# A change to a kernel

A Trainium2 kernel in raw Bass. Each change is traced through the code before it is run; then its result is given, and at the end why.

## The inputs

From the reference program:

~~~python
kernel_name = 'mk_conv_seq_d4_conv_nchw512_r4_ee6c19'
~~~

The reference program's inputs, by name, type and shape:

~~~text
x: float32 [16, 128, 32, 32]
L0_conv_qkv_w: float32 [384, 128]
L0_conv_qkv_b: float32 [384]
L0_conv_proj_w: float32 [128, 128]
L0_conv_proj_b: float32 [128]
L1_conv_s_B: float32 [4, 128, 32, 32]
L2_conv_pre_g: float32 [128]
L2_conv_pre_b: float32 [128]
L2_conv_norm_g: float32 [128]
L2_conv_norm_b: float32 [128]
L2_conv_post_g: float32 [128]
L2_conv_post_b: float32 [128]
L2_conv_pos_emb: float32 [1, 128, 32, 32]
L2_conv_wq: float32 [128, 128]
L2_conv_wk: float32 [128, 128]
L2_conv_wv: float32 [128, 128]
L2_conv_wq0: float32 [64, 128]
L2_conv_wq1: float32 [64, 128]
L2_conv_wk0: float32 [64, 128]
L2_conv_wk1: float32 [64, 128]
L2_conv_wv0: float32 [64, 128]
L2_conv_wv1: float32 [64, 128]
L2_conv_sa_w1: float32 [16, 128, 1, 1]
L2_conv_sa_b1: float32 [16]
L2_conv_sa_w2: float32 [16, 16, 3, 3]
L2_conv_sa_b2: float32 [16]
L2_conv_sa_w3: float32 [1, 16, 1, 1]
L2_conv_sa_b3: float32 [1]
L2_conv_ff_w1: float32 [128, 256]
L2_conv_ff_b1: float32 [128]
L2_conv_ff_w2: float32 [128, 128]
L2_conv_ff_b2: float32 [128]
L2_conv_out_w: float32 [128, 128]
L2_conv_out_b: float32 [128]
L3_conv_Wq: float32 [16, 128]
L3_conv_bq: float32 [16]
L3_conv_Wk: float32 [16, 128]
L3_conv_bk: float32 [16]
L3_conv_Wv: float32 [128, 128]
L3_conv_bv: float32 [128]
L3_conv_gamma: float32 [1]
~~~

## The kernel

This version passes the check below. Parts that the changes do not touch are left out, as marked.

~~~python
from contextlib import ExitStack
import numpy as np
import concourse.bass as bass
from concourse import mybir
F32, BF16 = mybir.dt.float32, mybir.dt.bfloat16
ACT, ALU, AX = mybir.ActivationFunctionType, mybir.AluOpType, mybir.AxisListType
P = 128
NB = 16
SIDE = 32
N = SIDE * SIDE
KC = N // P
HEADS, HD = 8, P // 8
# ... lines 13 to 44 left out
        self.kind, self.heads, self.first, self.width = kind, heads, first, width
        self.narrow = width == 32
class Plan:
    def __init__(self, groups, proj, order):
        self.groups, self.proj, self.order = groups, proj, order
# ... lines 50 to 52 left out
        self.mixed = self.d_group is not None
# ... lines 54 to 68 left out
        return [("qk", b, t) for t in range(2 * self.tiles)] + [("split", b)]
# ... lines 70 to 81 left out
    def make_steps(self, g, ahead, far, maxes):
        last = g == len(self.groups) - 1
        if self.single:
# ... lines 85 to 87 left out
            qk = [("load", 2)], self.qk_steps(2) if far else []
# ... lines 89 to 114 left out
    def image(self, tail, ahead, far=True):
# ... lines 116 to 154 left out
    def bank_of(self, section, i):
        bank = i % BANKS
        fills = lambda steps: len(range(bank, len(self.banked(steps)), BANKS))
        pro, first, usual, nearly, last = (fills(x) for x in (self.prologue, self.first, self.usual, self.nearly, self.last))
        now = i // BANKS + 1
        where, p = section
        if where == "prologue":
            return bank, 0, now
        if where == "loop":
            return bank, 2 * usual, pro + first + (p - 1) * usual + now
        if where == "peeled" and p < NB - 1:
            return bank, 0, pro + (first + (p - 1) * usual if p else 0) + now
        before_last = pro + first + (NB - 3) * usual + nearly
        return bank, 0, before_last + (last if where == "epilogue" else 0) + now
    def half_before(self, u):
        halves = 2 * self.units
# ... lines 171 to 196 left out
def attention(nc, tag, plan, shared, W, x_in, xe_in, res_in, out, scratch, scale_q, bias, final):
    G = plan.groups
    zero, ident, ones, pick = (shared[n] for n in ("zero", "ident", "ones", "pick"))
    S = bool(plan.s_groups)
    D, WIDE, narrow = plan.d_heads, plan.wide_heads, any(g.narrow for g in G)
    s_heads = sum(G[g].heads for g in plan.s_groups)
    rows_q = HD * s_heads
    with ExitStack() as ctx:
        sb = lambda name, shape, dt: ctx.enter_context(nc.sbuf_tensor(f"{tag}_{name}", shape, dt))
        sem = lambda name: nc.alloc_semaphore(f"{tag}_{name}")
# ... lines 207 to 210 left out
        xin = sb("xin", [P, N], F32)
        xe = sb("xe", [P, N], F32) if xe_in is not None else xin
        if S:
            qkf = sb("qkf", [P, plan.tiles, N], F32)
# ... lines 215 to 220 left out
        if D:
            dq = [[sb(f"dqk{w}{p}", [65, D, N], F32) for p in range(1)] * 2 for w in range(2)]
            turned = sb("turned", [P, P], F32)
# ... lines 224 to 237 left out
        x_loaded = sem("x_loaded")
# ... lines 239 to 268 left out
        n_g = len(G)
# ... lines 270 to 272 left out
        n_loads = 2 if xe_in is not None else 1
# ... lines 274 to 361 left out
        def _(pe):
            half_of = lambda t, half: t[:, 512 * half:512 * half + 512]
            def do(step, image, bank):
# ... lines 365 to 374 left out
                    nc.tensor.matmul(dst[split_rows, :], W["qk"][t // 2], half_of(xin, t % 2), start=True, stop=True).then_inc(full, 1)
# ... lines 376 to 401 left out
                if kind == "scores":
                    g, kc, h = step[2:]
                    u = plan.unit(g, kc, h)
                    if (kc, h) == (0, 0):
                        if G[g].kind == "S":
                            n_s = len(plan.s_groups)
# ... lines 408 to 470 left out
        def _(act):
            def do(step, image, bank):
                kind, b = step[0], image.plus(step[1])
                p = b.parity
                if kind == "qk":
# ... lines 476 to 481 left out
                    src, how = bk[bank[0]][split_rows, :], dict(bias=bias["qk"][w], scale=scale_q if w == 0 else 1.0)
# ... lines 483 to 487 left out
                if kind == "dqk":
                    w, h, half = step[2:]
                    act.wait_ge(bank_full[bank[0]], bank[1])
                    nc.scalar.activation(dq[w][p][0:64, h, 512 * half:512 * half + 512], bk[bank[0]][0:64, :], ACT.Identity,
                                         bias=bias["dqk"][w], scale=bias["dscale"] if w == 0 else 1.0).then_inc(bank_free[bank[0]], 1)
# ... lines 493 to 524 left out
        def _(dve):
            def do(step, image, bank):
# ... lines 527 to 554 left out
                if kind == "turn":
                    g = step[2]
                    if G[g].kind == "S":
                        n_s = len(plan.s_groups)
# ... lines 559 to 584 left out
                if kind == "proj":
# ... lines 586 to 597 left out
                    else:
                        dve.wait_ge(norm_done, b.times(n_norm, half + 1))
                        nc.vector.tensor_scalar(osb[0][:, cut], osb[0][:, cut], bias["v"], bias["gamma"], ALU.add, ALU.mult).then_inc(y_step, 1)
                        dve.wait_ge(y_step, b.times(2, half + 1))
                        nc.vector.tensor_tensor(y[:, cut], osb[0][:, cut], res[:, cut], ALU.add).then_inc(y_ready, 1)
                    if final != "gamma":
# ... lines 604 to 613 left out
            if D:
                nc.vector.memset(dq[1][0][64:65, :, :], 1.0).then_inc(const_ready, 1)
            nc.vector.memset(negm[:, :], 0.0).then_inc(const_ready, 1)
# ... lines 617 to 623 stand in the diff
    def __init__(self, kind, n, first):
        self.kind, self.n, self.first = kind, n, first
# ... lines 626 to 629 left out
def timetable(groups):
    n_g = len(groups)
    size = SLOTS * n_g
    mixed = any(g.kind == "D" for g in groups)
    at = []
    add = lambda time, *step: at.append((time, len(at), step))
    SCORE, VALUES, PIECE, EVAC, SCORE2, MAXIMA, MAXIMA2 = 0.05, 0.2, 0.7, 0.38, 0.45, 0.6, 0.8
    begin = 1 if mixed else -5
    for b in range(NB):
        start = b * size
# ... lines 640 to 648 stand in the diff
        add(ahead + begin + 6.5, "stackstore", b)
        for i in range(6):
            add(ahead + begin + 8.5 + i, "stackload", b, i)
        for i in range(2):
            piece(ahead + (begin + 4 if mixed else 2) + i, "v", b, i)
        if mixed:
            for i in range(2):
                piece(ahead + begin + 6 + i, "vd", b, i)
            for i in range(4):
                piece(ahead + begin + 8 + i, "dqk", b, i // 2, i % 2)
            add(ahead + begin + 12, "dsplit", b)
        for g, group in enumerate(groups):
# ... lines 661 to 689 left out
        done = start + size + (13 if mixed else 9)
        for i in range(4):
            piece(done + i, "proj", b, i)
# ... lines 693 to 695 left out
def numbered(steps, **uses):
    n, out = 0, {}
    for step in steps:
        if step[0] in uses:
# ... lines 700 to 706 stand in the diff
    d_g = next((g for g, x in enumerate(groups) if x.kind == "D"), None)
    s_heads = sum(g.n for g in groups if g.kind == "S")
    steps = timetable(groups)
    st_n = numbered(steps, qk=1, dqk=1, score=2)
    mr_n = numbered(steps, bound=1, v=1, vd=1, pair=1, turn=1, dsum=1, proj=1)
# ... lines 712 to 716 left out
    for b in range(NB):
        for g, group in enumerate(groups):
            wides += 64
            wide_n[b, g] = wides
    with ExitStack() as ctx:
        sb = lambda name, shape, dt=F32: ctx.enter_context(nc.sbuf_tensor(f"{tag}_{name}", shape, dt))
        sem = lambda name: nc.alloc_semaphore(f"{tag}_{name}")
# ... lines 724 to 728 left out
        xin = sb("xin", [P, N])
        xe = sb("xe", [P, N]) if mixed else xin
        qkf = sb("qkf", [P, 2, N])
# ... lines 732 to 735 left out
        osb = [[sb(f"osb{p}{g}", [P, N]) for g in range(n_g)] for p in range(2)]
# ... lines 737 to 743 left out
        res = sb("res", [P, N]) if res_in is not None else None
        n_w = 4 if mixed else 2
# ... lines 746 to 756 stand in the diff
            vd = [sb(f"vd{p}", [P, KC, P]) for p in range(2)]
            dmax = sb("dmax", [P, N], F16)
            sel = sb("sel", [P, P], F16)
            esum = [sb(f"esum{half}", [P, N])[:, :] for half in range(2)]
# ... lines 761 to 767 stand in the diff
        neg_ready, top_ready, smax_ready = sem("neg_ready"), sem("top_ready"), sem("smax_ready")
        esum_done, pv_done, evacuated = sem("esum_done"), sem("pv_done"), sem("evacuated")
        sums_in, inverse_ready, inverse_stored = sem("sums_in"), sem("inverse_ready"), sem("inverse_stored")
# ... lines 771 to 776 stand in the diff
        bank_of = lambda n: st[(n - 1) % 3]
        slot_of = lambda n: mr[(n - 1) % 2]
        smax_n = lambda b, g: 64 * (number(b, g) + 1)
        last_score = lambda b, g: st_n["score", b, g, 1, KC - 1, groups[g].twos - 1]
        exp_of = lambda b, g, half, kc: st_n["score", b, g, half, kc, groups[g].twos - 1]
        last_max = lambda b, g: mr_n["pair", b, g, groups[g].twos - 1, KC - 1, 1]
        @block.sync
        def _(sp):
            if res is not None:
                sp.dma_start(res[:, :], res_in[0]).then_inc(res_loaded, 16)
            for step in steps:
                kind, b = step[:2]
                p = b % 2
                if kind == "load":
                    if b:
                        sp.wait_ge(mr_full, max(mr_n[kind, b - 1, 1] for kind in (("v", "vd") if mixed else ("v",))))
                        sp.wait_ge(st_full, max(st_n[kind, b - 1, 1, 1] for kind in (("qk", "dqk") if mixed else ("qk",))))
                    sp.dma_start(xin[:, :], x_in[b]).then_inc(x_loaded, 16)
                    if mixed:
                        sp.dma_start(xe[:, :], xe_in[b]).then_inc(x_loaded, 16)
                if kind == "residual" and res is not None and b < NB:
                    sp.wait_ge(mr_free, mr_n["proj", b - 1, 3])
                    sp.dma_start(res[:, :], res_in[b]).then_inc(res_loaded, 16)
                if kind == "stackstore":
                    if b:
                        sp.wait_ge(stack_ready, 192 * b)
                    for w in range(2):
                        sp.wait_ge(q_split, 2 * b + w + 1)
                        sp.dma_start(scratch["halves"][w].rearrange("t p n -> p t n"), parts[w][:, :, :]).then_inc(parts_stored, 16)
# ... lines 806 to 844 left out
                if kind == "invstore":
# ... lines 846 to 849 left out
                    if j > 1:
                        sp.wait_ge(wide_ready, wide_n[(j - 2) // n_g, (j - 2) % n_g])
                    dst = scratch["inverse"][j % 2][0:n // 8]
                    sp.dma_start(dst.rearrange("h (a c) -> (h a) c", c=n), inverse[j % 2][:, 0:n]).then_inc(inverse_stored, 16)
                if kind == "wide":
# ... lines 855 to 861 left out
                    if groups[g].kind == "S":
                        for h in range(n):
                            src = scratch["inverse"][j % 2][h:h + 1, :].to_broadcast([rows, N])
                            sp.dma_start(wide[width * h:width * h + rows, :], src).then_inc(wide_ready, 16)
                    else:
                        for half in range(2):
                            for h in range(n):
                                src = scratch["inverse"][j % 2][half:half + 1, 512 * h:512 * h + 512].to_broadcast([rows, 512])
                                sp.dma_start(wide[width * h:width * h + rows, 512 * half:512 * half + 512], src).then_inc(wide_ready, 16)
                if kind == "store":
                    sp.wait_ge(mr_free, mr_n["proj", b, 3])
# ... lines 873 to 875 left out
        def _(pool):
            nought = zero[:, 0:1].to_broadcast([P, N])
            def halves_of(src, dst, step, at, done):
# ... lines 879 to 904 stand in the diff
                        if b:
                            pool.wait_ge(parts_stored, 32 * b)
                        halves_of(qkf[:, w, :], parts[w], split_step, 2 * b + w + 1, q_split)
                if kind == "dsplit":
                    for w in range(2):
                        pool.wait_ge(st_free, st_n["dqk", b, w, 1])
                        if b > 1:
                            pool.wait_ge(st_full, last_score(b - 2, d_g))
                        halves_of(dqf[:, w, :], dparts[w][p], dsplit_step, 2 * b + w + 1, d_split)
                if kind == "esum":
                    g, half, kc = step[2:]
                    src, dst = flat(e[quad(b, g, half, kc) % 4][:, 0:2, :]), esum[half]
                    pool.wait_ge(st_free, exp_of(b, g, half, kc))
                    if kc == 0:
                        if b:
                            pool.wait_ge(mr_full, mr_n["dsum", b - 1, g])
# ... lines 921 to 924 left out
                if kind == "norm":
# ... lines 926 to 930 left out
                    nc.gpsimd.tensor_tensor(osb[p][g][:, :], osb[p][g][:, :], wide[:, :], ALU.mult).then_inc(norm_done, 1)
        @block.tensor
        def _(pe):
            pe.wait_ge(const_ready, 7 + 2 * mixed)
            for step in steps:
                kind, b = step[:2]
                p = b % 2
                if step in mr_n:
                    n = mr_n[step]
                    slot = slot_of(n)
                    if n > 2:
                        pe.wait_ge(mr_free, n - 2)
                if step in st_n:
                    n = st_n[step]
                    if n > 3:
                        pe.wait_ge(st_free, n - 3)
                if kind == "bound":
                    pe.wait_ge(wr_ready, b + 1)
                    nc.tensor.matmul(slot[:, 0, 0:n_w], ones[:, :], wr[:, :], start=True, stop=True).then_inc(mr_full, 1)
                if kind == "qk":
                    w, half = step[2:]
                    nc.tensor.matmul(bank_of(n), W["qk"][w], half_of(xin, half), start=True, stop=True).then_inc(st_full, 1)
                if kind == "dqk":
                    w, half = step[2:]
                    nc.tensor.matmul(bank_of(n), W["dqk"][w], half_of(xe if w == 0 else xin, half), start=True, stop=True).then_inc(st_full, 1)
                if kind in ("v", "vd"):
                    for c in range(4):
                        at = P * (4 * step[2] + c)
                        mm = nc.tensor.matmul(slot[:, 0, P * c:P * c + P], xin[:, at:at + P], W[kind], start=True, stop=True)
# ... lines 960 to 1005 left out
                if kind == "pv":
                    g, half, kc = step[2:]
                    width = groups[g].width
                    if kc == 0:
                        if half == 0:
                            pe.wait_ge(mr_free, mr_n["v" if width == 32 else "vd", b, 1])
# ... lines 1012 to 1014 left out
                    pe.wait_ge(st_free, exp_of(b, g, half, kc))
# ... lines 1016 to 1028 left out
                if kind == "proj":
                    cut = slice(256 * step[2], 256 * step[2] + 256)
                    pe.wait_ge(norm_done, n_g * (b + 1))
                    for g in range(n_g):
                        mm = nc.tensor.matmul(slot[:, 0, 0:256], W["proj"][g], osb[p][g][:, cut], start=(g == 0), stop=(g == n_g - 1))
                    mm.then_inc(mr_full, 1)
        @block.scalar
        def _(act):
            for step in steps:
                kind, b = step[:2]
                p = b % 2
                if kind == "qk":
# ... lines 1041 to 1062 stand in the diff
                    q = quad(b, g, half, kc)
                    if q >= 4 and i == 0:
                        was = q - 4
                        ob, og, oh, ok = was // SLOTS // n_g, was // SLOTS % n_g, was % SLOTS // KC, was % KC
# ... lines 1067 to 1077 stand in the diff
                        act.wait_ge(mr_full, mr_n["proj", b - 2, 3])
                    act.wait_ge(pv_done, pv_n["pv", b, g, half, KC - 1])
                    nc.scalar.activation(half_of(osb[p][g], half), po, ACT.Copy).then_inc(evacuated, 1)
        @block.vector
        def _(dve):
# ... lines 1083 to 1087 left out
                nc.vector.memset(negm[p][:, :], 0.0)
            nc.vector.memset(wide[:, :], 0.0).then_inc(const_ready, 1)
# ... lines 1090 to 1098 stand in the diff
            mm.then_inc(weighed, 1)
            if "qk" in bias:
                for w in range(2):
                    mm = nc.vector.tensor_reduce(nothing[:, w:w + 1], bias["qk"][w], AX.X, ALU.max, apply_absolute_value=True)
                mm.then_inc(weighed, 1)
            else:
                nc.vector.memset(nothing[:, :], LEAST).then_inc(weighed, 1)
            dve.wait_ge(weighed, 5)
            nc.vector.tensor_scalar(nothing[:, :], nothing[:, :], LEAST, None, ALU.add).then_inc(weighed, 1)
            dve.wait_ge(weighed, 6)
            dve.wait_ge(const_ready, 5 + 2 * mixed)
            for p in range(2):
                nc.vector.memset(vs[p][:, :, :, 16:17], 1.0).then_inc(const_ready, 1)
            if mixed:
                for h in range(2):
                    nc.vector.memset(sel[64 * h:64 * h + 2, :], STEP)
            for step in steps:
                kind, b = step[:2]
                p = b % 2
                if step in mr_n:
# ... lines 1119 to 1138 stand in the diff
                    dve.wait_ge(mr_full, n)
                    nc.vector.reciprocal(over[:, :], slot[:, 0, 0:n_w])
                    nc.vector.tensor_copy(reach[:, :], slot[:, 0, 0:n_w]).then_inc(mr_free, 1)
                if kind in ("v", "vd"):
                    blocks = slice(4 * step[2], 4 * step[2] + 4)
                    if b > 1:
                        dve.wait_ge(pv_done, pv_n["pv", b - 2, n_g - 1, 1, KC - 1])
                    dve.wait_ge(mr_full, n)
                    if kind == "v":
                        nc.vector.tensor_copy(vs[p][:, blocks, :, 0:16],
                                              slot[:, 0, :].rearrange("p (c h d) -> p c h d", c=4, d=HD)).then_inc(mr_free, 1)
                    else:
                        nc.vector.tensor_copy(vd[p][:, blocks, :], slot[:, 0, :].rearrange("p (c m) -> p c m", c=4)).then_inc(mr_free, 1)
                if kind == "pair":
# ... lines 1153 to 1157 left out
                    nc.vector.tensor_reduce(mx[j % 2][:, :, i, qc, half], slot[:, :, :], AX.X, ALU.max).then_inc(mr_free, 1)
                if kind == "lowest":
                    g = step[2]
                    j = number(b, g)
                    dve.wait_ge(mr_free, last_max(b, g))
                    if j > 1:
                        dve.wait_ge(mr_free, mr_n["turn", (j - 2) // n_g, (j - 2) % n_g])
                    twos = groups[g].twos
                    nc.vector.tensor_reduce(negm[j % 2][:, 0:2 * twos * KC].rearrange("p (h i c) -> p h i c", h=2, c=KC), mx[j % 2][:, :, 0:twos, :, :],
                                            AX.X, ALU.max, negate=True).then_inc(neg_ready, 1)
# ... lines 1168 to 1221 left out
def before(b, n=1):
    return not (isinstance(b.k, int) and 2 * b.k + b.p - n < 0)
def statistics(nc, tag, shared, x_in, images, mean, cov):
    with ExitStack() as ctx:
        sb = lambda name, shape: ctx.enter_context(nc.sbuf_tensor(f"{tag}_{name}", shape, F32))
        sem = lambda name: nc.alloc_semaphore(f"{tag}_{name}")
# ... lines 1228 to 1235 left out
        turned = [[pairs[p][:, h, :] for h in range(2)] for p in range(2)]
# ... lines 1237 to 1296 left out
                    nc.gpsimd.tensor_tensor(dst, minus[b.parity][:, :], shared["zero"], ALU.subtract).then_inc(end_copied, 1)
# ... lines 1298 to 1341 left out
def whiten(nc, M, shared, mean, cov, move, offset):
    with ExitStack() as ctx:
        sb = lambda name, shape: ctx.enter_context(nc.sbuf_tensor(f"w_{name}", shape, F32))
        sem = lambda name: nc.alloc_semaphore(f"w_{name}")
# ... lines 1346 to 1350 left out
        ratio = sb("ratio", [P, 1])
        root = sb("root", [P, 1])
        power = sb("power", [P, 1])
# ... lines 1354 to 1360 left out
        ratio_ready, root_ready, product, moved, offset_made = (
# ... lines 1362 to 1406 left out
        def _(pe):
            pe.wait_ge(diagonal_ready, 2)
            nc.tensor.matmul(p_trace[:, 0:2], M["block"], diagonal[:, :], start=True, stop=True).then_inc(trace_ready, 1)
# ... lines 1410 to 1423 left out
            nc.tensor.matmul(p_end[:, 0:P], yz[:, 0, 1, :], yz[:, 1, 0, :], start=True, stop=True).then_inc(product, 1)
            pe.wait_ge(moved, 1)
            nc.tensor.matmul(p_trace[:, 0:1], move, mean[0], start=True, stop=True).then_inc(offset_made, 1)
class GroupNorm:
    def __init__(self, sb, name, gain, shift):
# ... lines 1429 to 1432 left out
        self.rstd = [sb(f"{name}_rstd{p}", [P, 1]) for p in range(2)]
        self.a = [sb(f"{name}_a{p}", [P, 1]) for p in range(2)]
# ... lines 1435 to 1440 stand in the diff
    nc.vector.bn_stats(g.parts[p][:, 6:12], x[:, 512:N]).then_inc(step, 1)
    dve.wait_ge(step, at(2))
# ... lines 1443 to 1445 left out
    nc.vector.scalar_tensor_tensor(out=g.pair[p][:, 1:2], in0=g.pair[p][:, 0:1], scalar=g.pair[p][:, 0:1],
                                   in1=g.pair[p][:, 1:2], op0=ALU.mult, op1=ALU.add).then_inc(step, 1)
def norm_variance(nc, dve, g, p, ps, b, step):
# ... lines 1449 to 1451 left out
    nc.vector.scalar_tensor_tensor(out=g.var[p][:, :], in0=g.group[p][:, 0:1], scalar=g.group[p][:, 0:1],
                                   in1=g.group[p][:, 1:2], op0=ALU.mult, op1=ALU.subtract).then_inc(step, 1)
    dve.wait_ge(step, at(6))
    nc.vector.tensor_scalar(g.var[p][:, :], g.var[p][:, :], -1.0, EPS_GN, ALU.mult, ALU.add).then_inc(step, 1)
def norm_factors(nc, dve, g, p, b, step):
    at = lambda n: b.times(GN_STEPS, n)
    nc.vector.tensor_tensor(g.a[p][:, :], g.rstd[p][:, :], g.gain, ALU.mult).then_inc(step, 1)
    dve.wait_ge(step, at(8))
    nc.vector.scalar_tensor_tensor(out=g.b[p][:, :], in0=g.group[p][:, 0:1], scalar=g.a[p][:, :], in1=g.shift,
# ... lines 1461 to 1467 stand in the diff
        pair = lambda name, shape: [sb(f"{name}{p}", shape) for p in range(2)]
        flat = lambda t: t[:, :, :].rearrange("p a b -> p (a b)")
        x0, h, xg, xs = pair("x0", [P, N]), pair("h", [P, N]), pair("xg", [P, N]), pair("xs", [P, N])
        pos = sb("pos", [P, N])
# ... lines 1472 to 1475 left out
        power = sb("power", [P, 1])
        g1, g2 = GroupNorm(sb, "g1", V["c_pre_g"], V["c_pre_b"]), GroupNorm(sb, "g2", V["c_norm_g"], V["c_norm_b"])
        p_h, p_s1, p_s3, small = shared["bank_pairs"]
        p_s2, p_g = small[:, 0:1, :], small[:, 1:2, :]
        const_ready, pos_loaded, loaded, h_made, h_ready, h_stored = (
            sem("const_ready"), sem("pos_loaded"), [sem(f"loaded{p}") for p in range(2)], sem("h_made"), sem("h_ready"),
            [sem(f"h_stored{p}") for p in range(2)])
        step1, step2, group1, group2, rstd1, rstd2 = (
            sem("step1"), sem("step2"), sem("group1"), sem("group2"), sem("rstd1"), sem("rstd2"))
        xg_ready, x_ready = sem("xg_ready"), sem("x_ready")
# ... lines 1486 to 1492 stand in the diff
        @block.sync
        def _(sp):
            sp.dma_start(pos[:, :], pos_in).then_inc(pos_loaded, 16)
            def do(name, b):
# ... lines 1497 to 1500 left out
                if name == "load":
                    if before(b, 2):
                        sp.wait_ge(h_made, b.times(1, -1))
                    sp.dma_start(x0[p][:, :], x_in[row]).then_inc(loaded[p], 16)
                if name == "stats1":
                    sp.wait_ge(h_ready, b.times(1, 1))
                    sp.dma_start(h_out[row], h[p][:, :]).then_inc(h_stored[p], 16)
                if name == "out":
                    sp.wait_ge(gated_ready, b.times(1, 1))
                    sp.dma_start(gated_out[row], gated[:, :]).then_inc(gated_stored, 16)
                    sp.wait_ge(normed_ready, b.times(1, 1))
                    sp.dma_start(normed_out[row], normed[:, :]).then_inc(normed_stored, 16)
# ... lines 1513 to 1582 left out
        def _(act):
            def do(name, b):
                p = b.parity
                if name == "move":
# ... lines 1587 to 1589 left out
                    nc.scalar.activation(h[p][:, :], flat(p_h), ACT.Identity, bias=offset).then_inc(h_ready, 1)
                if name == "conv1":
# ... lines 1592 to 1594 left out
                    nc.scalar.activation(th1[:, :], flat(p_s1)[0:96, :], ACT.Tanh, bias=halves[0], scale=0.5).then_inc(th1_ready, 1)
                if name == "gate2":
# ... lines 1597 to 1599 left out
                    nc.scalar.activation(th2[:, :], p_s2[0:64, 0, :], ACT.Tanh, bias=halves[1], scale=0.5).then_inc(th2_ready, 1)
                if name == "norm1":
# ... lines 1602 to 1604 left out
                    nc.scalar.activation(xg[p][:, :], h[p][:, :], ACT.Identity, bias=g1.b[p][:, :], scale=g1.a[p][:, :]).then_inc(xg_ready, 1)
                if name == "gate3":
# ... lines 1607 to 1609 left out
                    nc.scalar.activation(th3[:, :], flat(p_s3), ACT.Tanh, bias=halves[2], scale=0.5).then_inc(th3_ready, 1)
                if name == "out":
                    act.wait_ge(step2, b.times(GN_STEPS, GN_STEPS))
                    if before(b, 1):
                        act.wait_ge(normed_stored, b.times(16))
                    nc.scalar.activation(normed[:, :], xs[p][:, :], ACT.Identity, bias=g2.b[p][:, :], scale=g2.a[p][:, :]).then_inc(normed_ready, 1)
            pipeline(act, stages, do)
        @block.vector
# ... lines 1618 to 1623 stand in the diff
                if name == "stats1":
                    dve.wait_ge(h_ready, b.times(1, 1))
# ... lines 1626 to 1634 left out
                if name == "conv1":
# ... lines 1636 to 1638 left out
                    nc.vector.tensor_scalar(u1[:, :], flat(p_s1)[0:96, :], V["c_s1b"], 0.5, ALU.add, ALU.mult).then_inc(u1_ready, 1)
                if name == "field":
# ... lines 1641 to 1643 left out
                    for dx in range(3):
# ... lines 1645 to 1648 left out
                        nc.vector.scalar_tensor_tensor(out=field[rows, 1:SIDE + 1, dst], in0=a, scalar=1.0, in1=c,
                                                       op0=ALU.add, op1=ALU.mult).then_inc(field_ready, 1)
# ... lines 1651 to 1665 left out
def feed_forward(nc, M, V, shared, half_b1, ff_in, h_in, out):
    with ExitStack() as ctx:
        sb = lambda name, shape: ctx.enter_context(nc.sbuf_tensor(f"f_{name}", shape, F32))
        sem = lambda name: nc.alloc_semaphore(f"f_{name}")
# ... lines 1670 to 1673 left out
        power = sb("power", [P, 1])
# ... lines 1675 to 1867 left out
def program(nc, x, style, pos, mats, vecs, at, vat, out, scratch):
    with ExitStack() as ctx:
        sb = lambda name, shape: ctx.enter_context(nc.sbuf_tensor(name, shape, F32))
        sem = lambda name: ctx.enter_context(nc.semaphore(name))
        wt, vt = sb("mats_sb", [P, mats.shape[1]]), sb("vecs_sb", [P, vecs.shape[1]])
        made = sb("made", [P, 16])
        zero = made[:, 0:1]
        a_out = made[:, 2:3]
        halves = [made[0:96, 3:4], made[0:64, 4:5], made[:, 5:6]]
# ... lines 1877 to 1882 stand in the diff
        shared = {"bank_pairs": bank_pairs, "zero": zero, "ident": M["ident"], "ones": M["ones"], "pick": M["pick"]}
        head_scale = float(P) ** -0.5
        constants_loaded, product_made, setup_made = sem("constants_loaded"), sem("product_made"), sem("setup_made")
        ps = bank_pairs[0][:, 0, :]
        with nc.Block() as block:
# ... lines 1888 to 1892 left out
            def _(pe):
                pe.wait_ge(constants_loaded, 32)
                nc.tensor.matmul(ps[:, 0:1], M["a_proj0"], V["a_vb0"], start=True, stop=False)
                nc.tensor.matmul(ps[:, 0:1], M["a_proj1"], V["a_vb1"], start=False, stop=True).then_inc(product_made, 1)
            @block.vector
            def _(dve):
                nc.vector.memset(zero, 0.0).then_inc(setup_made, 1)
                dve.wait_ge(constants_loaded, 32)
                for dst, src in zip(halves + [half_b1], (V["c_s1b"], V["c_s2b"], V["c_s3b"], V["c_ff_b1"])):
                    nc.vector.tensor_scalar(dst, src, 0.5, None, ALU.mult).then_inc(setup_made, 1)
                dve.wait_ge(product_made, 1)
                nc.vector.tensor_tensor(a_out, ps[:, 0:1], V["a_pb"], ALU.add).then_inc(setup_made, 1)
                dve.wait_ge(setup_made, 6)
        with nc.cleanup_on_exit():
            attend(
# ... lines 1908 to 1914 stand in the diff
            move = sb("move", [P, P])[:, :]
            with nc.cleanup_on_exit():
                statistics(nc, "s", shared, style, STYLES, mean[1], covs[1])
            with nc.cleanup_on_exit():
                statistics(nc, "b", shared, scratch["y0"], NB, mean[0], covs[0])
            with nc.cleanup_on_exit():
# ... lines 1921 to 1934 stand in the diff
            attention(
                nc, "d", Plan([Group("S", 1, 0, P)], False, "swwswpwswwswpw"), shared,
                {"qk": [M["d_qk"]], "vd": M["d_v"]},
                scratch["z"], None, scratch["z"], out, scratch["parts"], 1.0,
                {"qk": [V["d_qkb"]], "v": V["d_vb"], "gamma": V["d_gamma"]}, "gamma")
def kernel(**inputs):
# ... lines 1941 to 1954 left out
    between = lambda name, shape, dt: nc.dram_tensor(name, shape, dt, kind="Internal").ap()
    scratch = {name: between(name, (NB, P, N), F32) for name in ("y0", "h", "sh", "se", "ff", "z")}
# ... lines 1957 to 1962 left out
~~~

## The check

Each version is built for the chip and then run in the instruction-level simulator with its race detector on. The run must end, and the outputs must be finite and agree with the reference within bounds. A version can fail by a data race, a semaphore race, a deadlock, NaN or inf, wrong values, a read of memory that it has not written, or a refusal by the build. The simulator fills memory that was never written with NaN and refuses most reads of bytes that still belong to an earlier tile.

## Change 1, to the kernel above

~~~diff
--- before.py
+++ after.py
@@ -617,7 +617,7 @@
             walk(dve, plan, do)
 F16 = mybir.dt.float16
 PRODUCTS = [(0, 0), (0, 1), (1, 0)]
-REACH = 2.0 ** 13
+REACH = 2.0 ** 15.9
 STEP = 2.0 ** 15
 LEAST = 1e-30
 class Heads:
@@ -640,9 +640,11 @@
         ahead = start - size
         piece = lambda slot, *step: add(slot + PIECE, *step)
         add(ahead - size + begin + 12.5 if mixed else ahead - size + 4.5, "load", b)
-        add(ahead + begin - 4 + 0.9, "reach", b)
-        piece(ahead + begin - 2, "bound", b)
-        add(ahead + begin - 2 + 0.31, "scales", b)
+        if b == 0 or not mixed:
+            add(ahead + begin - 4 + 0.9, "reach", b)
+            piece(ahead + begin - 3, "bound", b)
+            add(ahead + begin - 3 + 0.71, "ratio", b)
+            add(ahead + begin - 1.5, "scales", b)
         for i in range(4):
             piece(ahead + begin + i, "qk", b, i // 2, i % 2)
         add(ahead + begin + 3.95, "split", b)
@@ -700,7 +702,7 @@
             n += uses[step[0]]
             out[step] = n
     return out
-def attend(nc, tag, groups, shared, W, x_in, xe_in, res_in, out, scratch, scale_s, scale_d, bias, final):
+def attend(nc, tag, groups, shared, W, x_in, xe_in, res_in, out, scratch, scale_s, scale_d, bias, most, final):
     zero, ident, ones = (shared[n] for n in ("zero", "ident", "ones"))
     n_g = len(groups)
     mixed = any(g.kind == "D" for g in groups)
@@ -746,11 +748,10 @@
         largest, nothing = sb("largest", [P, n_w]), sb("nothing", [P, n_w])
         xm, wr = sb("xm", [P, 2]), sb("wr", [P, n_w])
         reach, over = sb("reach", [P, n_w]), sb("over", [P, n_w])
-        level, rescale = sb("level", [P, n_w]), sb("rescale", [P, 2])
-        factor = [sb(f"factor{i}", [P, n_w]) for i in range(3)]
-        shift = [sb(f"shift{i}", [P, 2]) for i in range(3)]
-        back = [sb(f"back{i}", [P, 2]) for i in range(3)]
-        product = sb("product", [P, 2])
+        power, rescale = sb("power", [P, 2]), sb("rescale", [P, 2])
+        parted, balance, turned = sb("parted", [P, 2]), sb("balance", [P, 2]), sb("turned", [P, 2])
+        factor = [sb(f"factor{p}", [P, 2, 2]) for p in range(2)]
+        shift = [sb(f"shift{p}", [P, 2]) for p in range(2)]
         if mixed:
             dqf = sb("dqf", [P, 2, N])
             dparts = [[sb(f"dparts{w}{p}", [P, 2, N], F16) for p in range(2)] for w in range(2)]
@@ -761,7 +762,8 @@
             dsum = sb("dsum", [P, 512])
         const_ready, weighed = sem("const_ready"), sem("weighed")
         x_loaded, res_loaded = sem("x_loaded"), sem("res_loaded")
-        xm_ready, wr_ready, level_step, scaled = sem("xm_ready"), sem("wr_ready"), sem("level_step"), sem("scaled")
+        xm_ready, wr_ready, ratio_step, balanced = sem("xm_ready"), sem("wr_ready"), sem("ratio_step"), sem("balanced")
+        turn_step, factored, scaled = sem("turn_step"), sem("factored"), sem("scaled")
         st_full, st_free, mr_full, mr_free = sem("st_full"), sem("st_free"), sem("mr_full"), sem("mr_free")
         split_step, q_split, dsplit_step, d_split = sem("split_step"), sem("q_split"), sem("dsplit_step"), sem("d_split")
         parts_stored, stack_ready = sem("parts_stored"), sem("stack_ready")
@@ -771,6 +773,8 @@
         wide_ready, norm_done, stored = sem("wide_ready"), sem("norm_done"), sem("stored")
         block = ctx.enter_context(nc.Block())
         n_loads = 2 if mixed else 1
+        n_s = 1 + mixed
+        set_of = lambda b: 0 if most is not None else b
         half_of = lambda t, half: t[:, 512 * half:512 * half + 512]
         number = lambda b, g: b * n_g + g
         quad = lambda b, g, half, kc: SLOTS * number(b, g) + KC * half + kc
@@ -879,26 +883,25 @@
                 nc.gpsimd.tensor_tensor(dst[:, 0, :], src, nought, ALU.add).then_inc(step, 1)
                 pool.wait_ge(step, at)
                 nc.gpsimd.tensor_tensor(dst[:, 1, :], src, dst[:, 0, :], ALU.subtract).then_inc(done, 1)
-            pool.wait_ge(weighed, 6)
+            pool.wait_ge(weighed, 7)
             for step in steps:
                 kind, b = step[:2]
                 p = b % 2
+                if kind == "ratio":
+                    pool.wait_ge(mr_free, mr_n["bound", b])
+                    nc.gpsimd.tensor_tensor(parted[:, 0:n_s], reach[:, 1:1 + n_s], over[:, 0:n_w:3], ALU.mult).then_inc(ratio_step, 1)
+                    pool.wait_ge(ratio_step, 2 * b + 1)
+                    nc.gpsimd.tensor_tensor(parted[:, 0:n_s], parted[:, 0:n_s], rescale[:, 0:n_s], ALU.mult).then_inc(ratio_step, 1)
+                    pool.wait_ge(ratio_step, 2 * b + 2)
+                    nc.gpsimd.tensor_tensor(balance[:, 0:n_s], parted[:, 0:n_s], power[:, 0:n_s], ALU.pow).then_inc(balanced, 1)
                 if kind == "scales":
-                    third = b % 3
-                    pool.wait_ge(mr_free, mr_n["bound", b])
-                    if b > 2:
-                        pool.wait_ge(st_free, last_score(b - 3, n_g - 1))
-                    nc.gpsimd.tensor_tensor(factor[third][:, :], over[:, :], level[:, :], ALU.mult).then_inc(level_step, 1)
-                    nc.gpsimd.tensor_tensor(product[:, 0:1], reach[:, 0:1], reach[:, 1:2], ALU.mult).then_inc(level_step, 1)
-                    if mixed:
-                        nc.gpsimd.tensor_tensor(product[:, 1:2], reach[:, 2:3], reach[:, 3:4], ALU.mult).then_inc(level_step, 1)
-                    n_d = 2 + mixed
-                    pool.wait_ge(level_step, n_d * b + n_d)
-                    if "qk" in bias:
-                        for w in range(2):
-                            nc.gpsimd.tensor_tensor(shift[third][:, w:w + 1], bias["qk"][w], factor[third][:, w:w + 1], ALU.mult)
-                    nc.gpsimd.tensor_tensor(back[third][:, 0:1 + mixed], product[:, 0:1 + mixed], rescale[:, 0:1 + mixed],
-                                            ALU.mult).then_inc(scaled, 1)
+                    pool.wait_ge(factored, 2 * b + 2)
+                    for w in range(2):
+                        if "qk" in bias:
+                            mm = nc.gpsimd.tensor_tensor(shift[b % 2][:, w:w + 1], bias["qk"][w], factor[b % 2][:, w, 0:1], ALU.mult)
+                        else:
+                            mm = nc.gpsimd.tensor_tensor(shift[b % 2][:, w:w + 1], zero, zero, ALU.add)
+                    mm.then_inc(scaled, 1)
                 if kind == "split":
                     for w in range(2):
                         pool.wait_ge(st_free, st_n["qk", b, w, 1])
@@ -1041,22 +1044,20 @@
                     w, half = step[2:]
                     n = st_n[step]
                     if (w, half) == (0, 0):
-                        act.wait_ge(scaled, b + 1)
+                        act.wait_ge(scaled, set_of(b) + 1)
                     if b:
                         act.wait_ge(q_split, 2 * (b - 1) + w + 1)
                     act.wait_ge(st_full, n)
-                    how = dict(bias=shift[b % 3][:, w:w + 1]) if "qk" in bias else {}
-                    nc.scalar.activation(qkf[:, w, 512 * half:512 * half + 512], bank_of(n), ACT.Identity,
-                                         scale=factor[b % 3][:, w:w + 1], **how).then_inc(st_free, 1)
+                    nc.scalar.activation(qkf[:, w, 512 * half:512 * half + 512], bank_of(n), ACT.Identity, bias=shift[set_of(b) % 2][:, w:w + 1],
+                                         scale=factor[set_of(b) % 2][:, w, 0:1]).then_inc(st_free, 1)
                 if kind == "dqk":
                     w, half = step[2:]
                     n = st_n[step]
                     if b:
                         act.wait_ge(d_split, 2 * (b - 1) + w + 1)
                     act.wait_ge(st_full, n)
-                    col = 3 - w
                     nc.scalar.activation(dqf[:, w, 512 * half:512 * half + 512], bank_of(n), ACT.Identity,
-                                         scale=factor[b % 3][:, col:col + 1]).then_inc(st_free, 1)
+                                         scale=factor[set_of(b) % 2][:, w, 1:2]).then_inc(st_free, 1)
                 if kind == "score":
                     g, half, kc, i = step[2:]
                     n = st_n[step]
@@ -1067,11 +1068,9 @@
                         act.wait_ge(pv_done, pv_n["pv", ob, og, oh, ok])
                         if groups[og].kind == "D":
                             act.wait_ge(esum_done, esum_n["esum", ob, og, oh, ok])
-                    d = int(groups[g].kind == "D")
                     for h in range(2):
                         act.wait_ge(st_full, n - 1 + h)
-                        nc.scalar.activation(e[q % 4][:, 2 * i + h, :], bank_of(n - 1 + h), ACT.Exp,
-                                             scale=back[b % 3][:, d:d + 1]).then_inc(st_free, 1)
+                        nc.scalar.activation(e[q % 4][:, 2 * i + h, :], bank_of(n - 1 + h), ACT.Exp).then_inc(st_free, 1)
                 if kind == "evac":
                     g, half = step[2:]
                     if b > 1:
@@ -1090,9 +1089,9 @@
             if mixed:
                 nc.vector.memset(dmax[:, :], 0.0).then_inc(const_ready, 1)
                 nc.vector.memset(sel[:, :], 0.0).then_inc(const_ready, 1)
-            nc.vector.memset(level[:, :], REACH).then_inc(weighed, 1)
-            nc.vector.memset(rescale[:, 0:1], scale_s / REACH / REACH).then_inc(weighed, 1)
-            nc.vector.memset(rescale[:, 1:2], scale_d / REACH / REACH).then_inc(weighed, 1)
+            nc.vector.memset(power[:, :], 0.5).then_inc(weighed, 1)
+            nc.vector.memset(rescale[:, 0:1], scale_s).then_inc(weighed, 1)
+            nc.vector.memset(rescale[:, 1:2], scale_d).then_inc(weighed, 1)
             weights = W["qk"] + ([W["dqk"][1], W["dqk"][0]] if mixed else [])
             for i, w in enumerate(weights):
                 mm = nc.vector.tensor_reduce(largest[:, i:i + 1], w, AX.X, ALU.max, apply_absolute_value=True)
@@ -1119,20 +1118,29 @@
                     n = mr_n[step]
                     slot = slot_of(n)
                 if kind == "reach":
-                    dve.wait_ge(x_loaded, 16 * n_loads * (b + 1))
                     if b:
                         dve.wait_ge(mr_full, mr_n["bound", b - 1])
-                    nc.vector.tensor_reduce(xm[:, 0:1], xin[:, :], AX.X, ALU.max, apply_absolute_value=True).then_inc(xm_ready, 1)
-                    if mixed:
-                        nc.vector.tensor_reduce(xm[:, 1:2], xe[:, :], AX.X, ALU.max, apply_absolute_value=True).then_inc(xm_ready, 1)
-                    dve.wait_ge(xm_ready, n_loads * (b + 1))
-                    most = 3 if mixed else 2
-                    mm = nc.vector.scalar_tensor_tensor(out=wr[:, 0:most], in0=largest[:, 0:most], scalar=xm[:, 0:1], in1=nothing[:, 0:most],
-                                                        op0=ALU.mult, op1=ALU.add)
-                    if mixed:
-                        mm = nc.vector.scalar_tensor_tensor(out=wr[:, 3:4], in0=largest[:, 3:4], scalar=xm[:, 1:2], in1=nothing[:, 3:4],
+                    if most is None:
+                        dve.wait_ge(x_loaded, 16 * n_loads * (b + 1))
+                        nc.vector.tensor_reduce(xm[:, 0:1], xin[:, :], AX.X, ALU.max, apply_absolute_value=True).then_inc(xm_ready, 1)
+                        dve.wait_ge(xm_ready, b + 1)
+                    for w in range(n_w):
+                        x_most = xm[:, 0:1] if most is None else most[w // 3]
+                        mm = nc.vector.scalar_tensor_tensor(out=wr[:, w:w + 1], in0=largest[:, w:w + 1], scalar=x_most, in1=nothing[:, w:w + 1],
                                                             op0=ALU.mult, op1=ALU.add)
                     mm.then_inc(wr_ready, 1)
+                if kind == "scales":
+                    if b > 1:
+                        dve.wait_ge(st_free, st_n["qk", b - 2, 1, 1])
+                    dve.wait_ge(balanced, b + 1)
+                    nc.vector.reciprocal(turned[:, 0:n_s], balance[:, 0:n_s]).then_inc(turn_step, 1)
+                    nc.vector.scalar_tensor_tensor(out=factor[b % 2][:, 0, 0:n_s], in0=over[:, 0:n_w:3], scalar=REACH, in1=balance[:, 0:n_s],
+                                                   op0=ALU.mult, op1=ALU.min).then_inc(factored, 1)
+                    dve.wait_ge(turn_step, 2 * b + 1)
+                    nc.vector.tensor_tensor(turned[:, 0:n_s], turned[:, 0:n_s], rescale[:, 0:n_s], ALU.mult).then_inc(turn_step, 1)
+                    dve.wait_ge(turn_step, 2 * b + 2)
+                    nc.vector.scalar_tensor_tensor(out=factor[b % 2][:, 1, 0:n_s], in0=over[:, 1:1 + n_s], scalar=REACH, in1=turned[:, 0:n_s],
+                                                   op0=ALU.mult, op1=ALU.min).then_inc(factored, 1)
                 if kind == "bound":
                     if b:
                         dve.wait_ge(scaled, b)
@@ -1435,6 +1443,7 @@
         self.b = [sb(f"{name}_b{p}", [P, 1]) for p in range(2)]
         self.gain, self.shift = gain, shift
 GN_STEPS = 10
+MOST_GN = 65.0
 def norm_statistics(nc, dve, g, p, x, b, step, begun):
     at = lambda n: b.times(GN_STEPS, n)
     nc.vector.bn_stats(g.parts[p][:, 0:6], x[:, 0:512]).then_inc(step, 1)
@@ -1461,7 +1470,7 @@
                                    op0=ALU.mult, op1=ALU.subtract).then_inc(step, 1)
     dve.wait_ge(step, at(9))
     nc.vector.tensor_scalar(g.b[p][:, :], g.b[p][:, :], -1.0, None, ALU.mult).then_inc(step, 1)
-def gate(nc, M, V, shared, halves, move, offset, x_in, pos_in, h_out, normed_out, gated_out):
+def gate(nc, M, V, shared, halves, move, offset, x_in, pos_in, h_out, normed_out, gated_out, most):
     with ExitStack() as ctx:
         sb = lambda name, shape: ctx.enter_context(nc.sbuf_tensor(f"g_{name}", shape, F32))
         sem = lambda name: nc.alloc_semaphore(f"g_{name}")
@@ -1486,7 +1495,7 @@
         s1_made, th1_ready, u1_ready, field_ready = sem("s1_made"), sem("th1_ready"), sem("u1_ready"), sem("field_ready")
         s2_made, th2_ready, u2_ready, s2_ready = sem("s2_made"), sem("th2_ready"), sem("u2_ready"), sem("s2_ready")
         s3_made, th3_ready, gated_ready, normed_ready = sem("s3_made"), sem("th3_ready"), sem("gated_ready"), sem("normed_ready")
-        gated_stored, normed_stored = sem("gated_stored"), sem("normed_stored")
+        gated_stored, normed_stored, most_step = sem("gated_stored"), sem("normed_stored"), sem("most_step")
         block = ctx.enter_context(nc.Block())
         stages = [("load", 0), ("move", 1), ("gate2", 3), ("conv1", 2), ("conv3", 3), ("stats1", 1), ("field", 2), ("group1", 1),
                   ("conv2", 2), ("factors1", 1), ("gate3", 3), ("out", 3), ("norm1", 1), ("stats2", 2), ("group2", 2), ("factors2", 2)]
@@ -1618,6 +1627,23 @@
         def _(dve):
             nc.vector.memset(power[:, :], -0.5).then_inc(const_ready, 1)
             nc.vector.memset(field[:, :, :], 0.0).then_inc(const_ready, 1)
+            normed_most, gated_most = most
+            gain, rest = sb("gain", [P, 2]), sb("rest", [P, 4])
+            mm = None
+            for i, (scale, add) in enumerate((("c_norm_g", "c_norm_b"), ("c_pre_g", "c_pre_b"))):
+                nc.vector.tensor_reduce(gain[:, i:i + 1], V[scale], AX.X, ALU.max, apply_absolute_value=True)
+                mm = nc.vector.tensor_reduce(rest[:, i:i + 1], V[add], AX.X, ALU.max, apply_absolute_value=True)
+            mm.then_inc(most_step, 1)
+            dve.wait_ge(pos_loaded, 16)
+            nc.vector.tensor_reduce(rest[:, 2:3], pos[:, :], AX.X, ALU.max, apply_absolute_value=True).then_inc(most_step, 1)
+            dve.wait_ge(most_step, 2)
+            nc.vector.tensor_tensor(rest[:, 3:4], rest[:, 1:2], rest[:, 2:3], ALU.add).then_inc(most_step, 1)
+            nc.vector.scalar_tensor_tensor(out=normed_most, in0=gain[:, 0:1], scalar=MOST_GN, in1=rest[:, 0:1], op0=ALU.mult, op1=ALU.add)
+            dve.wait_ge(most_step, 3)
+            nc.vector.scalar_tensor_tensor(out=gated_most, in0=gain[:, 1:2], scalar=MOST_GN, in1=rest[:, 3:4],
+                                           op0=ALU.mult, op1=ALU.add).then_inc(most_step, 1)
+            dve.wait_ge(most_step, 4)
+            nc.vector.tensor_scalar(gated_most, gated_most, 2.0, None, ALU.mult)
             dve.wait_ge(const_ready, 2)
             def do(name, b):
                 p = b.parity
@@ -1877,6 +1903,7 @@
         half_b1 = made[:, 6:7]
         mean = [made[:, 7:8], made[:, 8:9]]
         offset = made[:, 9:10]
+        most = [made[:, 10:11], made[:, 11:12]]
         M = {n: wt[0:rows, a:b] for n, (rows, a, b) in at.items()}
         V = {n: vt[0:rows, a:b] for n, (rows, a, b) in vat.items()}
         bank_pairs = [ctx.enter_context(nc.psum_tensor(f"banks{i}", [P, 2, 512], F32))[:, :, :] for i in range(4)]
@@ -1908,7 +1935,7 @@
                 nc, "a", [Heads("S", 4, 0), Heads("S", 4, 4)], shared,
                 {"qk": [M["a_q"], M["a_k"]], "v": M["a_v"], "proj": [M["a_proj0"], M["a_proj1"]]},
                 x, None, x, scratch["y0"], scratch, head_scale, 0.0,
-                {"qk": [V["a_qb"], V["a_kb"]], "out": a_out}, "bias")
+                {"qk": [V["a_qb"], V["a_kb"]], "out": a_out}, None, "bias")
         with ExitStack() as inner:
             sb = lambda name, shape: inner.enter_context(nc.sbuf_tensor(name, shape, F32))
             covs = [sb("cov_content", [P, P])[:, :], sb("cov_style", [P, P])[:, :]]
@@ -1921,14 +1948,14 @@
                 whiten(nc, M, shared, mean, covs, move, offset)
             with nc.cleanup_on_exit():
                 gate(nc, M, V, shared, halves + [V["c_s2b"]], move, offset, scratch["y0"], pos,
-                     scratch["h"], scratch["sh"], scratch["se"])
+                     scratch["h"], scratch["sh"], scratch["se"], most)
         with nc.cleanup_on_exit():
             attend(
                 nc, "c", [Heads("S", 4, 0), Heads("S", 4, 4), Heads("D", 2, 0)], shared,
                 {"qk": [M["c_q"], M["c_k"]], "v": M["c_v"], "dqk": [M["c_dq"], M["c_dk"]],
                  "vd": M["c_vd"], "proj": [M["c_ff0"], M["c_ff1"], M["c_ff2"]]},
                 scratch["sh"], scratch["se"], None, scratch["ff"], scratch, float(HD) ** -0.5,
-                0.5 * 64.0 ** -0.5, {}, "plain")
+                0.5 * 64.0 ** -0.5, {}, most, "plain")
         with nc.cleanup_on_exit():
             feed_forward(nc, M, V, shared, half_b1, scratch["ff"], scratch["h"], scratch["z"])
         with nc.cleanup_on_exit():
~~~

### Trace

1. The hunks, in the diff's order.
- `REACH` goes from 2^13 to 2^15.9.
- Timetable: `reach`, `bound`, the new `ratio`, and `scales` are issued for every b when unmixed, and only for b = 0 when mixed.
- `attend` gains `most`.
- SBUF: `level`, `factor` x3, `shift` x3, `back`, `product` go. `power`, `parted`, `balance`, `turned`, `factor` [P,2,2] x2 and `shift` x2 come.
- Semaphores: `level_step` goes. `ratio_step`, `balanced`, `turn_step`, `factored` come.
- `n_s` and `set_of` are added.
- Pool: the opening wait becomes `weighed` 7. There is a new `ratio` body and a new `scales` body.
- Act: `qk` and `dqk` read the new factors. `score` drops its scale.
- DVE start: `power` replaces `level`, with three increments of `weighed` as before.
- DVE loop: `reach` waits for `x_loaded` only when `most is None`. A `scales` body is added.
- Gate: `MOST_GN`, `most_step`, `gain` and `rest` produce `most`.
- `program`: `made[:, 10:12]` is passed to gate and to attention "c"; attention "a" gets None.

2. REACH. 2^15.9 is about 61,100, below fp16's largest value 65,504. The bound is a sum over input channels of largest weight times largest |x|, plus the bias magnitude, so factor times value stays within 61,100. The query factor is min(REACH/bq, balance) and the key factor min(REACH/bk, scale/balance), with balance = sqrt(bk/bq*scale). Unclamped, their product is `scale`, so dropping the scale from Exp is consistent. A clamp needs sqrt(bq*bk*scale) above 61,100. The data that would decide that are not printed, and nothing suggests such a size.

3. Unmixed order of one image (begin = -5): `reach` at begin-3.1, `bound` at begin-2.3, `ratio` at begin-2.29, `scales` at begin-1.5, first `qk` at begin+0.7. Is there a cycle among these?
- DVE evacuates `bound` and increments `mr_free`.
- Pool `ratio` waits for that and increments `balanced`.
- DVE `scales` waits `balanced >= b+1` and increments `factored` twice.
- Pool `scales` waits `factored >= 2b+2` and increments `scaled`.
- Act waits `scaled >= set_of(b)+1`.
For b = 0, `ratio_step` goes 1, 2, `turn_step` 1, 2, `factored` 1, 2. For b = 7 the waits are 15 and 16 on both step semaphores and 16 on `factored`. For b = 15 they are 31, 32 and 32. The chain is acyclic, provided each engine reaches its first step.

4. Does Pool reach its first step? Its opening wait is now:
`pool.wait_ge(weighed, 7)`
The increments of `weighed` on DVE in attention "a" are:
- `memset(power[:, :], 0.5)`: 1
- `memset(rescale[:, 0:1], scale_s)`: 2
- `memset(rescale[:, 1:2], scale_d)`: 3
- the last weight `tensor_reduce`, through `mm.then_inc(weighed, 1)`: 4
- the bias `tensor_reduce`, as "qk" is in bias: 5 (attention "c" takes the `memset(nothing, LEAST)` arm, also one)
- after `dve.wait_ge(weighed, 5)`, the `tensor_scalar` adding LEAST: 6
The next line is `dve.wait_ge(weighed, 6)`, followed by `const_ready` work with no `weighed` increment. The diff replaces three increments with three, so the total is 6 while the threshold went from 6 to 7.

5. Could a seventh increment sit in an omitted line? A few DVE lines before the memsets are not printed. The version before passed with `wait_ge(weighed, 5)` guarding a read and rewrite of `nothing` right after the fifth increment counted above. One more earlier increment would let that wait pass before the bias reduction had completed. It would also let the wait for 6 pass before the LEAST add. The Trainium skill's VectorE page says that back-to-back ops do not make a same-engine read-after-write safe, so such a miscount would have left a race in passing code. The counts 5 and 6 therefore close exactly on the printed increments. The printed Sync, Tensor and Scalar prologues have none, and Pool has none before its wait. Once Pool sits at the wait, a late increment would have to come from unseen step code, and none of the visible handlers touches `weighed`.

6. Following the stall in attention "a", b = 0: Pool never runs `ratio`, so `balanced` stays 0. DVE finishes `bound` and stops at `scales` on `balanced >= 1`. `factored` and `scaled` stay 0, and Act stops at `scaled >= 1` on the first `qk`. PE can issue the first three `qk` matmuls, then waits `st_free >= 1` for the fourth. Sync stops at its stack stores on `q_split`. No engine has an instruction left that raises `weighed`. This is a hang in the first phase of the program, on every schedule.

7. Input ordering in attention "c". The PE code for `qk`, printed whole, reads `half_of(xin, half)` with no wait on `x_loaded`. Before, `bound` waited for `wr_ready`, and DVE `reach` had waited for `x_loaded` for `xin` and `xe`. Now `most` is given, so `reach` skips that wait, and steps for b > 0 do not exist. PE's path to the first `qk` is `const_ready` 9 and `wr_ready` 1, neither fed by the load. For b = 0 the matmul and the DMA write of `xin` are unordered. For b = 1 the load waits only for earlier readers, and the new `qk` has no wait of its own on `x_loaded`. For b = 0 this would be a data race, in a phase that starts only after attention "a" ends.

8. Attention "a", same question: `most is None`, so the wait for `x_loaded` at 16*(b+1) stands and PE's `bound` inherits it through `wr_ready`. Ordered.

9. `factor` reuse in attention "a": DVE `scales` b writes `factor[b % 2]` after `st_free` of `qk` b-2's last evacuation. `shift` on Pool follows through `factored`. `parted` and `balance` are rewritten after `mr_free` of `bound` b, which DVE issues after `scaled >= b`, that is, after DVE's `scales` b-1. Ordered.

10. Shapes: unmixed, `over[:, 0:2:3]` is one column and `reach[:, 1:2]` one. Mixed, `over[:, 0:4:3]` gives columns 0 and 3 and `reach[:, 1:3]` gives 1 and 2, matching q, k, dk, dq. All Pool operands are SBUF tensors. `shift` for "c" adds `zero` to `zero`, each [P, 1].

11. Gate: `gain` and `rest[:, 0:2]` are covered by `most_step` 2, `rest[:, 3:4]` by 3 and `gated_most` by 4 before the in-place doubling. `made[:, 10:12]` has its writer before "c". The group norm bound of 65 exceeds the largest normalized value if a group has at most 4096 elements; the group size is not printed.

12. Two faults stand. The missing `x_loaded` order in "c" lies in a late phase. The wait for 7 against 6 increments stops attention "a" at Pool's first instruction, certain on any schedule and met first. The forecast is a deadlock.

Verdict before the run: it deadlocks (chance of passing: 3 in 100).

### Result

The version deadlocked.

~~~text
DeadlockException: Deadlock detected!
simulate(): machine quiescent with 52 timeline(s) still parked — deadlock:
  core 0 I-1041: parked on SemWait { wait: SyncWait { sync_type: semaphore, id: 104, ant_name: Some("a_weighed"), wait_mode: sem_ge_imm, wait_value: Some(7), wait_reg: None }, receive_overhead_ns: 8 }
  core 0 I-10959: parked on SemWait { wait: SyncWait { sync_type: semaphore, id: 113, ant_name: Some("a_scaled"), wait_mode: sem_ge_imm, wait_value: Some(1), wait_reg: None }, receive_overhead_ns: 4 }
  core 0 I-1416: parked on SemWait { wait: SyncWait { sync_type: semaphore, id: 115, ant_name: Some("a_st_free"), wait_mode: sem_ge_imm, wait_value: Some(1), wait_reg: None }, receive_overhead_ns: 29 }
[cut]
~~~

## Trying a fix

Steps 4 to 6: Pool's `a_weighed` wait for 7 meets six increments; Act's `a_scaled` wait for 1 and the `a_st_free` wait for 1, PE's, follow. The threshold becomes 6. Step 7's missing `x_loaded` order is mended at PE's first `qk` of each image.

~~~diff
--- before.py
+++ after.py
@@ -884,5 +884,5 @@
                 pool.wait_ge(step, at)
                 nc.gpsimd.tensor_tensor(dst[:, 1, :], src, dst[:, 0, :], ALU.subtract).then_inc(done, 1)
-            pool.wait_ge(weighed, 7)
+            pool.wait_ge(weighed, 6)
             for step in steps:
                 kind, b = step[:2]
@@ -953,4 +953,6 @@
                 if kind == "qk":
                     w, half = step[2:]
+                    if (w, half) == (0, 0):
+                        pe.wait_ge(x_loaded, 16 * n_loads * (b + 1))
                     nc.tensor.matmul(bank_of(n), W["qk"][w], half_of(xin, half), start=True, stop=True).then_inc(st_full, 1)
                 if kind == "dqk":
~~~

Six increments now release Pool. PE's wait counts both loads in "c" and one in "a", and precedes `dqk`, `v` and `vd` in the timetable. The next load waits for matmuls behind that wait, so its increments are ordered. No memory is added. The remaining risk is a left-out line that still expects scores scaled by `REACH`, or an unseen race in the gate's new bounds; both seem less likely than a pass. Chance of passing: 82 in 100.

The patched version passed the check.

The passing run, which was not on a chip, confirms that a threshold of 6 releases Pool and that the check then finds no race or wrong value. The patch cures the hang and keeps the rest of the change. In "c" the `x_loaded` wait also holds `qk` for the load of `xe`, which `qk` does not read, because one semaphore counts both loads; in "a" it repeats order that `reach` already gives. No run tested that hunk alone, so its need rests on the code. A wait placed only before `bound` would count in "c" only image 0's loads, since `bound` exists for image 0 alone.

## Why change 1 failed

The rule comes from the code: a `wait_ge` passes only if its semaphore gets that many increments, and none of those it needs may depend on the wait having passed. Before the change, Pool's threshold equalled what DVE issued, and it still covers the writes of `power` and `rescale` that Pool reads. The same missing increment would hang a chip (not run).

A second rule covers attention "c": a read of what a Sync DMA wrote needs, on its own path, a wait that proves that DMA complete. Formerly `reach` and `wr_ready` carried that wait to PE for every image. The deadlock came first, so no run shows this race.

The trace in hindsight. The forecast of a deadlock was right, by the right cause; step 4 decided it. Step 5 rested partly on left-out DVE lines, closed by reasoning from the old waits for 5 and 6; the parked wait and the pass at 6 settle that doubt. Step 6's Sync stop is not in the uncut part of the message. Step 7's race in attention "c" was never run by itself; the patched version orders it. Steps 2 and 11 left value ranges open, and the passing result settles them for the test's inputs only.

To carry over. When a change swaps the instructions that feed a counting semaphore, recount every increment in each configuration against each wait on it. When it also skips a step that carried a load's wait, check that every reader of the loaded buffer still inherits one.
